# A change to a kernel

A Trainium2 kernel in raw Bass. Each change is traced through the code before it is run; then its result is given, and at the end why.

## The inputs

From the reference program:

~~~python
kernel_name = 'mk_conv_seq_d2_conv_nhwc768_r4_295d19'
~~~

The reference program's inputs, by name, type and shape:

~~~text
x: float32 [1, 48, 48, 192]
L0_conv_qkv_w: float32 [192, 576]
L0_conv_qkv_b: float32 [576]
L0_conv_proj_w: float32 [192, 192]
L0_conv_proj_b: float32 [192]
L0_conv_rel_pos_h: float32 [95, 16]
L0_conv_rel_pos_w: float32 [95, 16]
L0_conv_ln1_g: float32 [192]
L0_conv_ln1_b: float32 [192]
L0_conv_ln2_g: float32 [192]
L0_conv_ln2_b: float32 [192]
L0_conv_mlp_w1: float32 [192, 768]
L0_conv_mlp_b1: float32 [768]
L0_conv_mlp_w2: float32 [768, 192]
L0_conv_mlp_b2: float32 [192]
L1_conv_g1: float32 [192]
L1_conv_be1: float32 [192]
L1_conv_g2: float32 [192]
L1_conv_be2: float32 [192]
L1_conv_w1: float32 [8, 24, 24, 2]
L1_conv_b1: float32 [8, 24, 2]
L1_conv_w2: float32 [8, 24, 24, 2]
L1_conv_b2: float32 [8, 24, 2]
L1_conv_fc1_w: float32 [192, 768]
L1_conv_fc1_b: float32 [768]
L1_conv_fc2_w: float32 [768, 192]
L1_conv_fc2_b: float32 [192]
~~~

## The kernel

This version passes the check below. Parts that the changes do not touch are left out, as marked.

~~~python
from contextlib import ExitStack
import concourse.bass as bass
from concourse import mybir
F32 = mybir.dt.float32
F16 = mybir.dt.float16
ALU = mybir.AluOpType
ACT = mybir.ActivationFunctionType
AX = mybir.AxisListType.X
ds = bass.ds
S = 48
N = S * S
C = 192
C2 = C // 2
NH = 12
HD = C // NH
SCALE = HD ** -0.5
T = 96
NT = N // T
CT = 4
NC = NT // CT
CW = CT * T
HID = 4 * C
HM = HID // 128
KT = N // 128
QW = 2 * CW
NQ = N // QW
STEPS = NQ * KT
GS = STEPS // NQ
MP = 5
MW = 464
GT = KT // NQ
GU = GT * MP
LEAD = 15
H3 = 3
OR = 6
OT = S // OR
KF = S // 2 + 1
NB = 8
BS = C // NB
R3 = S // 3
NV = 9
QR = 3 * HD + 4 * R3
LAM = 0.01
KG = 5
G = KF // KG
EPS = 1e-5
WS = 256.0
def rounds(eng, count, body):
    body(0)
    with eng.Fori(1, count) as c:
        body(c)
def chunks(eng, body):
    body(0, True)
    body(1, True)
    with eng.Fori(2, NC - 1) as c:
        body(c, True)
    body(NC - 1, False)
def wait_used(eng, sem, count):
    if not (isinstance(count, int) and count <= 0):
        eng.wait_ge(sem, count)
def norm_chunk(dve, nc, src, stats, mv, rstd, dst, sem, n, dst_free, beside_root=lambda: None):
    dve.nop(nofuse=True)
    for t in range(CT):
        ins = nc.vector.bn_stats(stats[:, t, :], src[:, t, :])
    ins.then_inc(sem["stats"], 1)
    dve.wait_ge(sem["stats"], n + 1)
# ... lines 67 to 70 left out
    dve.wait_ge(sem["mean"], n + 1)
    nc.vector.tensor_scalar(rstd[:, 0, :], mv[:, :, 1], EPS, None, ALU.add).then_inc(sem["var"], 1)
    beside_root()
    dve.wait_ge(sem["rstd"], n + 1)
# ... lines 75 to 79 left out
def norm_root(pool, nc, rstd, sem, n):
    pool.wait_ge(sem["var"], n + 1)
    nc.gpsimd.tensor_tensor(rstd[:, 1, :], rstd[:, 0, :], rstd[:, 2, :], ALU.pow).then_inc(sem["rstd"], 1)
def build(nc, d, out):
    ctx = ExitStack()
    with ctx:
        def sb(name, shape, dt=F32, where=ctx):
            return where.enter_context(nc.sbuf_tensor(name, shape, dt))
        def sem(name):
            return ctx.enter_context(nc.semaphore(name))
        def norm_sems(name):
            return {k: sem(f"{name}_{k}") for k in ("stats", "mean", "var", "rstd", "out")}
        kq_d = nc.dram_tensor("kq_d", (2, 2, C, N), F16).ap()
        qw_d = nc.dram_tensor("qw_d", (2, C, N), F16).ap()
        rel_d = nc.dram_tensor("rel_d", (2, NH, S, 2, N), F16).ap()
        m_d = nc.dram_tensor("m_d", (2, QW), F16).ap()
        u1_d = nc.dram_tensor("u1_d", (S, 2, KF, C), F32).ap()
        u2_d = nc.dram_tensor("u2_d", (S, 2, KF, C), F32).ap()
        attn = sb("attn", [T, NT, C])
        v_all = sb("v_all", [128, NH, KT, HD])
        w_qkv = sb("w_qkv", [C2 + 1, 2, 3 * C])
        w_proj = sb("w_proj", [C2, 2, C])
# ... lines 102 to 173 left out
        ps = ctx.enter_context(nc.psum_tensor("ps", [128, 8, 512], F32))
# ... lines 175 to 210 left out
        c_in = [sem("c_in0"), sem("c_in1")]
        k_in = [sem("k_in0"), sem("k_in1")]
        qv_in = [sem("qv_in0"), sem("qv_in1")]
# ... lines 214 to 270 left out
        NCONST = [0]
        FIRST = 16 * 5
        def load(eng, dst, src):
            eng.dma_start(dst, src, allow_slow_non_contiguous=True).then_inc(consts, 16)
            NCONST[0] += 16
        def load_weights(eng):
            load(eng, w_proj[:, :, :], d["L0_conv_proj_w"].rearrange("(k p) n -> p k n", p=C2))
            for i, bu in enumerate(("L0_conv_mlp_b1", "L1_conv_fc1_b")):
                load(eng, b_up[i][:, :], d[bu].rearrange("(m p) -> p m", p=128))
            load(eng, gain[1][:, :], d["L0_conv_ln2_g"].rearrange("(k p) -> p k", p=C2))
            load(eng, shift[1][:, :], d["L0_conv_ln2_b"].rearrange("(k p) -> p k", p=C2))
            load(eng, gain[2][:, :], d["L1_conv_g2"].rearrange("(k p) -> p k", p=C2))
            load(eng, shift[2][:, :], d["L1_conv_be2"].rearrange("(k p) -> p k", p=C2))
            for i, nm in enumerate(("L0_conv_proj_b", "L0_conv_mlp_b2", "L1_conv_g1", "L1_conv_be1", "L1_conv_fc2_b")):
                load(eng, rows[:, i, :], d[nm].rearrange("(o c) -> o c", o=1).to_broadcast([T, C]))
        def load_transforms(eng):
            load(eng, dft_w[:, :], d["c_dft_w"])
            load(eng, idft_w[:, :], d["c_idft_w"])
            load(eng, dft_h[:, :, :], d["c_dft_h"])
            load(eng, f_b1[:, :, :].rearrange("p r k -> p (r k)"), d["f_b1"].rearrange("r (k p) -> p (r k)", p=C2))
            for r in range(2):
                load(eng, f_b2[r * S:(r + 1) * S, :], d["f_b2"][r:r + 1, :].to_broadcast([S, C]))
        def load_filters(eng, layer):
            eng.wait_ge(fw_zero, 1)
            for b in range(NB):
                p0 = (b % 4) * BS
                load(eng, f_w[p0:p0 + BS, layer, b // 4, :, p0:p0 + BS],
                     d["f_w"][layer, :, b].rearrange("r k o -> k r o"))
        def wait_consts(eng):
            eng.wait_ge(consts, ALL_CONSTS)
        ALL_CONSTS = 16 * (1 + 4 + 2 + 5 + 3 + 1 + 2 + 2 * NB)
        assert GU * 6 == 2 * GS * 5
        GROUP_K = LEAD % 5 + 5
        STORES = (16 * 4, 16 * 2)
# ... lines 305 to 317 left out
        def chunk_of(x, c):
            return x[:, ds(c, 1), :, :, :].rearrange("p o k l t -> p (o k) l t")
        def is_at(n, head):
            return isinstance(n, int) and n == head
        def units_of(n):
            return units(is_at(n, 0), is_at(n, NH - 1))
        def flat(n):
            return [u for x in range(2 * STEPS) for u in units_of(n)[x]]
        before = [("max", 0, k) for k in range(GU)] + [("max", 1, k) for k in range(LEAD)]
        before.insert(GU + GROUP_K, ("mt", 0, 0))
        U_HEAD = len(flat(1))
        U_ALL = len(before) + len(flat(0)) + (NH - 2) * U_HEAD + len(flat(NH - 1)) + 1
        PAIRS = STEPS // 2
        def units_before(n):
            return len(before) + (0 if is_at(n, 0) else n * U_HEAD - 1)
        def units_to(n, kind, group):
            return units_before(n) + [u[:2] for u in flat(n)].index((kind, group)) + 1
        FREE_BANK = 2
        def ring_slot(n, p, u):
            if is_at(n, NH - 1) and flat(n)[u][:2] == ("out", 1):
                return FREE_BANK
            return (len(before) + (0 if is_at(n, 0) else p * U_HEAD - 1) + u) % RING
        def s4(p, s):
            return (p * STEPS + s) % 4
        RING = 3
        assert U_HEAD % RING == 0 and MW * (MP - 1) < N <= MW * MP <= 512 * MP
        POOL_TILES = 4
        AT_SLOT, PROJECT_SLOT, NORM_SLOT = 64, 72, 92
        def operand_tiles(s, i):
            b = 2 * (i % 4)
            if s % 2 == 0:
                o = [x[:, :, i * OR * S:(i + 1) * OR * S].rearrange("p n (b y) -> p b n y", b=2) for x in stage[s % 2]]
                return o, ps[0:2 * S, b:b + 2, 0:9 * S].rearrange("p b (n y) -> p b n y", n=H3)
            o = [x[:, :, :].rearrange("p n (h w) -> p (n h) w", w=S)[:, :, i * OR:(i + 1) * OR]
                 .rearrange("p x (b y) -> p x b y", b=2) for x in stage[s % 2]]
            return o, ps[0:2 * S, b:b + 2, 0:9 * S].rearrange("p b (y x) -> p x b y", y=3)
        @block.sync
        def _(sp):
            def load_x(c):
                wait_used(sp, ln1["out"], c - 1)
                sp.dma_start(xin2[c % 2][:, :, :], x_t[:, c * CT:(c + 1) * CT, :]).then_inc(x_in[c % 2], 16)
            def load_q96(k, c2):
                cols = slice(2 * c2 * CW, 2 * (c2 + 1) * CW)
                for r, part in enumerate((0, 1, 0)):
                    src = (kq_d[1, part], qw_d[part])[k][:, cols].rearrange("(x m) t -> m x t", m=2 * HD)
                    dst = q96[k][2 * HD * r:2 * HD * (r + 1), :, :, cols].rearrange("p g i t -> p (g i) t")
                    sp.dma_start(dst, src).then_inc(qw_in if k else qh_in[c2], 16)
            def load_q_rows(c2):
                for c in (2 * c2, 2 * c2 + 1):
                    sp.wait_ge(kq_out[c % 2], 64 * (c // 2 + 1))
                load_q96(0, c2)
            def load_q_columns(c2):
                for c in (2 * c2, 2 * c2 + 1):
                    sp.wait_ge(kqw_out[c % 2], 32 * (c // 2 + 1))
                load_q96(1, c2)
            def first(dst, src):
                sp.dma_start(dst, src, allow_slow_non_contiguous=True).then_inc(first_in, 16)
# ... lines 375 to 400 left out
            def load_c(n, p):
                parts = [(qc[0:HD, p, :], kq_d[1, 0:1, ds(n * HD, HD), :]),
                         (kc[0:HD, p, :], kq_d[0, 0:1, ds(n * HD, HD), :])]
                for ab in range(2):
                    parts.append((qc[HD + ab * S:HD + (ab + 1) * S, p, :], rel_d[ab, ds(n, 1), :, 0, :]))
                for dst, src in parts:
                    sp.dma_start(dst, src.rearrange("o p t -> (o p) t")).then_inc(c_in[p], 16)
            def load_k(n, p):
                for r, part in enumerate((0, 0, 1)):
                    sp.dma_start(ka[r * HD:(r + 1) * HD, p, :],
                                 kq_d[0, part:part + 1, ds(n * HD, HD), :].rearrange("o p t -> (o p) t"))\
                      .then_inc(k_in[p], 16)
            def load_qv(n, q, b):
                def rows(ab, i):
                    return rel_d[ab, ds(n, 1), i * R3:(i + 1) * R3, :, q * QW:(q + 1) * QW]\
                        .rearrange("o r h t -> (r h) o t").to_broadcast([2 * R3, 3, QW])
# ... lines 417 to 426 left out
                for dst, src in parts:
                    sp.dma_start(dst, src).then_inc(qv_in[b], 16)
            def m_through_dram(n, p, q, count):
                b = (p + q) % 2
                sp.wait_ge(unit_ok, count)
                sp.dma_start(m_d[b].rearrange("(k t) -> k t", t=128), mneg[:, :]).then_inc(m_out, 16)
                sp.wait_ge(m_out, 16 * (n * NQ + q + 1))
                sp.dma_start(qv[QR:QR + 1, b, :, :],
                             m_d[b:b + 1, :].unsqueeze(1).to_broadcast([1, NV, QW])).then_inc(qv_in[b], 16)
            def period(n, p):
                last = is_at(n, NH - 1)
                for q in range(1, NQ):
                    wait_used(sp, s_ps, n * STEPS + (q - 1) * GS)
                    load_qv(n, q, (p + q) % 2)
                    if q == 1 and not last:
                        load_k(n + 1, 1 - p)
                    m_through_dram(n, p, q, units_to(n, "mt", q))
                    if is_at(n, 0) and q == 1:
                        load_weights(sp)
                    if is_at(n, 0) and q == 2:
                        load_transforms(sp)
                    if is_at(n, 1):
                        load_filters(sp, q - 1)
                if last:
                    return
                if not is_at(n, NH - 2):
                    load_c(n + 2, p)
                sp.wait_ge(s_ps, n * STEPS + (NQ - 1) * GS)
                load_qv(n + 1, 0, 1 - p)
                m_through_dram(n + 1, 1 - p, 0, units_to(n, "mt", NQ))
            def store_rel(s, cols):
                heads = rel_d[s % 2, 2 * H3 * (s // 2):2 * H3 * (s // 2 + 1)]
                for hl in range(2):
                    sp.dma_start(heads[:, :, hl, cols].rearrange("(i e) r t -> (e r) i t", e=2),
                                 stage[s % 2][hl][:, :, cols]).then_inc(q_out[s % 2], 16)
            for s in range(4):
# ... lines 463 to 468 left out
                if s % 2 == 0:
                    for half in range(2):
                        sp.wait_ge(op_lo, s * OT + (half + 1) * OT // 2)
                        store_rel(s, slice(half * N // 2, (half + 1) * N // 2))
                else:
                    sp.wait_ge(op_lo, (s + 1) * OT)
                    store_rel(s, slice(0, N))
# ... lines 476 to 478 left out
                    for h in range(2):
                        r = 3 * HD + 2 * R3 * k + h
                        sp.dma_start(ka[r:r + 2 * R3 - 1:2, p, :], d["c_onehot"][(2 * k + h) * R3:(2 * k + h + 1) * R3, :])\
                          .then_inc(onehot_in[0], 16)
                sp.dma_start(ka[QR:QR + 1, p, :], d["c_onehot"][4 * R3:4 * R3 + 1, :]).then_inc(onehot_in[0], 16)
            load_k(0, 0)
            load_qv(0, 0, 0)
            m_through_dram(0, 0, 0, before.index(("mt", 0, 0)) + 1)
            load_c(1, 1)
            for i, (up, dn) in enumerate((("L0_conv_mlp_w1", "L0_conv_mlp_w2"), ("L1_conv_fc1_w", "L1_conv_fc2_w"))):
                sp.dma_start(w_up_f[i][:, :, :], d[up].rearrange("(k p) n -> p k n", p=C2)).then_inc(w_mlp_in, 16)
                sp.dma_start(w_dn_f[i][:, :, :], d[dn].rearrange("(k p) n -> p k n", p=128)).then_inc(w_mlp_in, 16)
            def two_periods(i):
                period(2 * i, 0)
                period(2 * i + 1, 1)
            rounds(sp, NH // 2 - 1, two_periods)
            period(NH - 2, 0)
            period(NH - 1, 1)
            def load_xr(c):
                wait_used(sp, xb_ok, c)
                sp.dma_start(xin[:, :, :], x_t[:, ds(c * CT, CT), :]).then_inc(xr_in, 16)
            u1_t = u1_d.rearrange("(t a) r k c -> (a r k) t c", a=2)
            u2_t = u2_d.rearrange("(t a) r k c -> (a r k) t c", a=2)
            def store_u1(c):
                sp.wait_ge(u_ok, c + 1)
                sp.dma_start(u1_t[:, ds(c * CT, CT), :], u_sb[:, :, :]).then_inc(u_out, 16)
            def block0(c, more):
                if more:
                    load_xr(c + 1)
                if not is_at(c, 0):
                    store_u1(c - 1)
            load_xr(0)
# ... lines 511 to 513 left out
            def f_load(g):
                for r in range(2):
                    sp.dma_start(f_in[r * S:(r + 1) * S, g % 2, :, :],
                                 u1_d[:, r, ds(g * KG, KG), :]).then_inc(f_in_ok[g % 2], 16)
            def f_store(g):
                sp.wait_ge(fu_ok, g + 1)
                for r in range(2):
                    sp.dma_start(u2_d[:, r, ds(g * KG, KG), :],
                                 f_u[r * S:(r + 1) * S, :, :]).then_inc(fu_out, 16)
# ... lines 523 to 530 left out
            def load_u2(c):
                wait_used(sp, iw_ps, c)
                sp.dma_start(u_sb[:, :, :], u2_t[:, ds(c * CT, CT), :]).then_inc(u2_in, 16)
            def store_out(c):
                sp.wait_ge(up1["sum"], c + 1)
                sp.dma_start(out_t[:, ds(c * CT, CT), :], y_sb[:, :, :]).then_inc(y_out, 16)
            def block1(c, more):
                if more:
                    load_u2(c + 1)
                if not is_at(c, 0):
                    store_out(c - 1)
            load_u2(0)
# ... lines 543 to 546 left out
        def _(pool):
# ... lines 548 to 555 left out
            def columns_first(c):
                wait_used(pool, kqw_out[c % 2], 32 * (c // 2))
                for i in range(2):
                    pool.wait_ge(kq_lo, 4 * c + 3 + i)
                    nc.gpsimd.tensor_copy(khlw[:, c % 2, i, :, :].rearrange("p l (w h) -> p l w h", w=S),
                                          khl[:, c % 2, 2 + i, :, :].rearrange("p l (h w) -> p l w h", w=S))\
                      .then_inc(qw_ok, 1)
# ... lines 563 to 578 left out
            def copy_v(n, p):
                nc.gpsimd.tensor_copy(v_ext[:, p, :, 0:HD],
                                      v_all[:, ds(n, 1), :, :].rearrange("p o j c -> p (o j) c")).then_inc(v_in, 1)
            copy_v(0, 0)
            copy_v(1, 1)
            pool.wait_ge(w_mlp_in, 64)
            for w in w_up_f + w_dn_f:
                nc.gpsimd.tensor_scalar(w[:, :, :], w[:, :, :], WS, None, ALU.mult).then_inc(w_scaled, 1)
            pool.wait_ge(w_scaled, 4)
            for i in range(2):
                for f, hi in ((w_up_f[i], w_up[i][:, :, 0, :]), (w_dn_f[i], w_dn[i][:, 0, :, :])):
                    nc.gpsimd.tensor_copy(hi, f[:, :, :]).then_inc(w_hi, 1)
            pool.wait_ge(w_hi, 4)
            for i in range(2):
                for f, hi, lo in ((w_up_f[i], w_up[i][:, :, 0, :], w_up[i][:, :, 1, :]),
                                  (w_dn_f[i], w_dn[i][:, 0, :, :], w_dn[i][:, 1, :, :])):
                    nc.gpsimd.tensor_tensor(lo, f[:, :, :], hi, ALU.subtract).then_inc(w_pair, 1)
            with pool.Fori(1, NH // 2) as i:
                for p in range(2):
                    pool.wait_ge(pv_ps, (2 * i + p - 1) * PAIRS)
                    copy_v(2 * i + p, p)
            wait_consts(pool)
            def lo_of_hidden(c, sems, tiles=range(HM)):
                for m in tiles:
                    pool.wait_ge(sems["hi"], c * HM + m + 1)
                    nc.gpsimd.tensor_tensor(hid[:, m, 1, :], hid_f[:, m, :], hid[:, m, 0, :],
                                            ALU.subtract).then_inc(sems["lo"], 1)
            def residual(c):
                pool.wait_ge(xr_in, 16 * (c + 1))
                wait_used(pool, x1_ok, c)
                nc.gpsimd.tensor_tensor(xb[:, :, :], xin[:, :, :],
                                        rows[:, 0:1, :].to_broadcast([T, CT, C]), ALU.add).then_inc(xb_ok, 1)
            def bias_into(c, row, norm, done):
                pool.wait_ge(norm["out"], c + 1)
                x1_c = x1[:, ds(c * CT, CT), :]
                nc.gpsimd.tensor_tensor(x1_c, x1_c, rows[:, row:row + 1, :].to_broadcast([T, CT, C]),
                                        ALU.add).then_inc(done, 1)
            def block0(c, more):
                if more:
                    residual(c + 1)
                lo_of_hidden(c, up0)
                if more:
                    norm_root(pool, nc, rstd, ln2, c + 1)
                if not is_at(c, 0):
                    skip(c - 1)
                if more:
                    bias_into(c + 1, 1, ln2, x1b_ok)
                norm_root(pool, nc, rstd, ln3, c)
            def skip(c):
                pool.wait_ge(h1_ok, c + 1)
                nc.gpsimd.tensor_tensor(r3[:, ds(c * CT, CT), :], h1[:, :, :], y_sb[:, :, :],
                                        ALU.add).then_inc(r3_ok, 1)
# ... lines 631 to 635 left out
            def block1(c, more):
                lo_of_hidden(c, up1, range(POOL_TILES))
                if more:
                    norm_root(pool, nc, rstd, ln4, c + 1)
                    bias_into(c + 1, 4, ln4, x3b_ok)
# ... lines 641 to 644 left out
        def _(act):
# ... lines 646 to 656 left out
            def in_key_order(x):
                return x.rearrange("p (j a b) -> p a j b", j=3, b=R3)
            def gain_bias(c):
                act.wait_ge(t1_ps, c + 1)
                wait_used(act, v_ps, c - 1)
                for k in range(2):
                    nc.scalar.activation(xnt[c % 2][0:C2, k, :], ps[0:C2, k, 0:CW], ACT.Identity,
                                         bias=shift[0][:, k:k + 1], scale=gain[0][:, k:k + 1])
                    nc.scalar.activation(in_key_order(xnk[c % 2][0:C2, k, :]),
                                         ps[0:C2, k, 0:CW].rearrange("p (a j b) -> p a j b", j=3, b=R3),
                                         ACT.Identity, bias=shift[0][:, k:k + 1],
                                         scale=gain[0][:, k:k + 1]).then_inc(xnt_ok, 1)
            gain_bias(0)
            def table_hi(i):
                act.wait_ge(rel_in, 240)
                nc.scalar.activation(rel_hi[i][:, :, :], rel[i][:, :, :], ACT.Copy).then_inc(rel_h16, 1)
            def table(i, e):
                act.wait_ge(rel_pair, i + 1)
                act.wait_ge(halves, 2)
                nc.scalar.activation(stat[i][:, :, e * S:(e + 1) * S], rel_hi[i][:, :, :], ACT.Copy,
                                     scale=half_of[:, e:e + 1]).then_inc(stat_done, 1)
# ... lines 678 to 700 left out
            def attn_chunk(c):
                wait_used(act, at_ps, c)
                nc.scalar.activation(at_c[:, :, :], attn[:, ds(c * CT, CT), :], ACT.Copy).then_inc(at_ok, 1)
            def attn_transposed(c, bank=4):
                act.wait_ge(at_ps, c + 1)
                wait_used(act, pr_ps, c)
                nc.scalar.activation(at_t[:, :, :], ps[0:C2, bank:bank + 2, 0:CW], ACT.Copy).then_inc(att_ok, 1)
            def norm_transposed(c, i, ps_sem, done, bank=4):
                act.wait_ge(ps_sem, c + 1)
                wait_used(act, x_lo, c + i * NC)
                for k in range(2):
                    nc.scalar.activation(xnt_f[:, k, :], ps[0:C2, bank + k, 0:CW], ACT.Identity,
                                         bias=shift[1 + i][:, k:k + 1], scale=gain[1 + i][:, k:k + 1])\
                      .then_inc(done, 1)
                act.wait_ge(done, 2 * c + 2)
                nc.scalar.activation(chunk_of(xnt_all, c)[:, :, 0, :], xnt_f[:, :, :], ACT.Copy).then_inc(x_hi, 1)
            def period(n, p):
                for s in range(STEPS):
                    act.wait_ge(s_ps, n * STEPS + s + 1)
                    if not (is_at(n, 0) and s < 4):
                        act.wait_ge(pv_ps, n * PAIRS + (s - 4) // 2 + 1)
                    nc.scalar.activation(prob[:, s4(p, s), :].rearrange("p (a b) -> p a b", a=2),
                                         ps[:, 3 + 2 * (s % 2):5 + 2 * (s % 2), 0:CW],
                                         ACT.Exp).then_inc(p_ok, 1)
                    if s == 1 and not is_at(n, 0):
                        out_group(n - 1, 1 - p, NQ - 1)
                    elif s % GS == 1 and s > 1:
                        out_group(n, p, s // GS - 1)
                    if is_at(n, NH - 1):
                        if s == AT_SLOT // 2 - 3:
                            act.wait_ge(unit_ok, units_to(n, "out", 0))
                            attn_chunk(0)
                        if s == AT_SLOT // 2 + 1:
                            attn_transposed(0, 0)
                        if s == NORM_SLOT // 2 + 1:
                            norm_transposed(0, 0, t2_ps, xn2_ok, 0)
            def out_group(n, p, q):
                par = (NQ * p + q) % 2
                act.wait_ge(pv_ps, n * PAIRS + (q + 1) * (GS // 2))
                if q == 2:
                    act.wait_ge(unit_ps, units_to(n, "out", 0))
                elif q == 1 and not is_at(n, 0):
                    act.wait_ge(unit_ps, units_to(n, "out", -1))
                elif q == 0 and not is_at(n, 0):
                    act.wait_ge(unit_ps, units_to(n - 1, "out", 1))
                nc.scalar.activation(o_sb[:, par, :], ps[:, 7, 0:CW], ACT.Copy).then_inc(o_ok, 1)
            period(0, 0)
            period(1, 1)
            with act.Fori(1, NH // 2 - 1) as i:
                period(2 * i, 0)
                period(2 * i + 1, 1)
            wait_consts(act)
            nc.scalar.activation(f_wn[:, :, :], f_w[:, 0, :, 1, :], ACT.Copy, scale=-1.0).then_inc(fw_neg, 1)
            period(NH - 2, 0)
            period(NH - 1, 1)
            out_group(NH - 1, 1, NQ - 1)
            def gelus(c, i, sems, between):
                wait_used(act, sems["lo"], c * HM)
                def hi(m):
                    act.wait_ge(sems["act"], c * HM + m + 1)
                    nc.scalar.activation(hid[:, m, 0, :], hid_f[:, m, :], ACT.Copy).then_inc(sems["hi"], 1)
                for m in range(HM):
                    if m == 2:
                        between()
# ... lines 765 to 772 left out
            def spectrum(c):
                act.wait_ge(fw_ps, c + 1)
                wait_used(act, u_out, 16 * c)
                nc.scalar.activation(u_sb[:, :, :].rearrange("p (a b) c -> p a (b c)", a=2),
                                     ps[0:4 * KF, 6:8, 0:2 * C], ACT.Copy).then_inc(u_ok, 1)
            def block0(c, more):
                if more:
                    if is_at(c, 1):
                        act.wait_ge(unit_ok, U_ALL)
                    attn_chunk(c + 1)
                gelus(c, 0, up0, lambda: attn_transposed(c + 1) if more else None)
                if not is_at(c, 0):
                    spectrum(c - 1)
                if more:
                    norm_transposed(c + 1, 0, t2_ps, xn2_ok)
            chunks(act, block0)
            spectrum(NC - 1)
            def f_transformed(g):
                act.wait_ge(fh_ps, g + 1)
                wait_used(act, f1_ps, g)
                nc.scalar.activation(f_x[:, :, :, :, :].rearrange("p a k r h -> p a (k r h)"),
                                     ps[0:C2, 0:2, 0:KG * 2 * S], ACT.Copy).then_inc(fx_ok, 1)
            def f_inverse(g):
                act.wait_ge(fi_ps, g + 1)
                wait_used(act, fu_out, 32 * g)
                nc.scalar.activation(f_u[:, 0:4, :].rearrange("p (a b) c -> p a (b c)", a=2),
                                     ps[0:2 * S, 4:6, 0:2 * C], ACT.Copy)
                nc.scalar.activation(f_u[:, 4, :], ps[0:2 * S, 6, 0:C], ACT.Copy).then_inc(fu_ok, 1)
# ... lines 801 to 816 left out
            def block1(c, more):
                gelus(c, 1, up1, lambda: None)
                if more:
                    norm_transposed(c + 1, 1, t4_ps, xn4_ok)
# ... lines 821 to 823 left out
        def _(pe):
            def mm(o, l, r, start=True, stop=True):
                return nc.tensor.matmul(o, l, r, start=start, stop=stop)
            def mm_quarters(bank, w, l, r):
                for c in range(0, 128, 32):
                    ins = nc.tensor.matmul(ps[c:c + 32, bank, 0:w], l[:, c:c + 32], r, start=True, stop=True,
                                           tile_position=(0, c))
                return ins
            def transposes(src, bank):
                for k in range(2):
                    for t in range(CT):
                        ins = nc.tensor.transpose(ps[0:C2, bank + k, t * T:(t + 1) * T],
                                                  src[:, t, k * C2:(k + 1) * C2], ident[0:T, 0:T])
                return ins
            pe.wait_ge(first_in, FIRST)
            def transpose_chunk(c):
                pe.wait_ge(ln1["out"], c + 1)
                wait_used(pe, xnt_ok, 2 * c)
                transposes(xh2[c % 2], 0).then_inc(t1_ps, 1)
# ... lines 843 to 845 left out
            for c in range(NC):
# ... lines 847 to 849 left out
                for i in range(4):
                    wait_used(pe, kq_lo, 4 * (c - 1) + i + 1)
                    col = (C if i < 2 else 0) + (i % 2) * C2
                    xn = (xnk if i < 2 else xnt)[c % 2]
                    mm(ps[0:C2, 2 + i, 0:CW], w_qkv[0:C2, 0, col:col + C2], xn[0:C2, 0, :], stop=False)
                    mm(ps[0:C2, 2 + i, 0:CW], w_qkv[:, 1, col:col + C2], xn[:, 1, :],
# ... lines 856 to 866 left out
            def op_tile(s, i):
# ... lines 868 to 870 left out
                for j in range(OR):
                    r, bank = OR * i + j, ps[0:2 * S, 2 * (i % 4) + j // 3, 0:9 * S]
                    if s % 2 == 0:
                        x = q96[0][:, g, :, r * S:(r + 1) * S]
                        o = bank.rearrange("p (n y) -> p n y", n=H3)[:, :, (j % 3) * S:(j % 3 + 1) * S]
                    else:
                        x = q96[1][:, g, :, :].rearrange("p i (b w h) -> p (i b) w h", b=NC, w=S)[:, :, r, :]
                        o = bank.rearrange("p (y x z) -> p y x z", y=3, z=8)[:, j % 3, :, :]
                    ins = mm(o, stat[s % 2][:, r, :], x)
                ins.then_inc(op_ps, 1)
            for s in range(4):
                for i in range(OT):
                    if s == 0:
                        pe.wait_ge(qh_in[(OR * (i + 1) - 1) // 16], 48)
                    elif s == 1 and i == 0:
                        pe.wait_ge(qw_in, 48 * NC // 2)
                    op_tile(s, i)
            pe.wait_ge(op_lo, 4 * OT)
            pe.wait_ge(onehot_in[1], 32)
            def ring_unit(n, p, unit, count, slot):
                kind, group, k = unit
                other = group // NQ % 2 if group > 0 else 0
                hp, q = (p + other) % 2, group % NQ
                if kind == "max" and q == 0 and k == 0:
                    pe.wait_ge(c_in[hp], 64 * (heads_like(n, p) + 1 + (p if other else 0)))
                if not (isinstance(count, int) and count < RING):
                    ends = is_at(n, NH - 1) and kind == "out" and group > 0
                    pe.wait_ge(unit_ok, count - (0 if ends else RING - 1))
                if kind == "max":
                    qt, w = q * GT + k // MP, k % MP * MW
                    end = min(w + MW, N)
                    mm_quarters(slot, end - w, qc[0:HD + 2 * S, hp, qt * 128:(qt + 1) * 128],
                                kc[0:HD + 2 * S, hp, w:end]).then_inc(unit_ps, 1)
                elif kind == "mt":
                    pe.wait_ge(mx_red, n * NQ + group + 1)
                    nc.tensor.matmul(ps[0:GT, slot, 0:128], mx[:, q * GT:(q + 1) * GT], ident[:, :],
                                     start=True, stop=True, tile_position=(0, 0)).then_inc(unit_ps, 1)
                else:
                    pe.wait_ge(o_ok, n * NQ + group + 1)
                    for t in range(CT):
                        for c in range(0, T, 32):
                            ins = nc.tensor.matmul(ps[c:c + 32, slot, t * 2 * (HD + 1):(t + 1) * 2 * (HD + 1)],
                                                   o_sb[:, (NQ * p + group) % 2, t * T + c:t * T + c + 32],
                                                   sel[:, :, :].rearrange("p h c -> p (h c)"), start=True,
                                                   stop=True, tile_position=(0, c))
                    ins.then_inc(unit_ps, 1)
            def attn_transposed(c, bank=4):
                pe.wait_ge(at_ok, c + 1)
                wait_used(pe, xn2_ok, 2 * c)
                transposes(at_c, bank).then_inc(at_ps, 1)
            def project(c, bank=6):
                pe.wait_ge(att_ok, c + 1)
                for t in range(CT):
                    for k in range(2):
                        ins = mm(ps[0:T, bank + t // 2, (t % 2) * C:(t % 2 + 1) * C],
                                 at_t[:, k, t * T:(t + 1) * T], w_proj[:, k, :], start=(k == 0), stop=(k == 1))
                ins.then_inc(pr_ps, 1)
            def norm_transposed(c, norm, done, bank=4):
                pe.wait_ge(norm["out"], c + 1)
                transposes(xh2[0], bank).then_inc(done, 1)
            def heads_like(n, p):
                return half[0] if half[0] is not None else n // 2
            half = [None]
            for u, unit in enumerate(before):
                ring_unit(0, 0, unit, u, u % RING)
            pe.wait_ge(v_one, 1)
            pe.wait_ge(onehot_in[0], 160)
            pe.wait_ge(sel_in, 16)
            def scores(n, p, s, j):
                k0, q = (s % GS) * 128, s // GS
                if j == 0 and (s >= 2 or not is_at(n, 0)):
                    pe.wait_ge(p_ok, n * STEPS + s - 1)
                v = (2 - s % GS // 6) * 3 + 2 - s % 3
                if s % GS == 0 and j == 0:
                    pe.wait_ge(qv_in[(p + q) % 2], 160 * (3 * heads_like(n, p) + (3 * p + q) // 2 + 1))
                ins = mm_quarters(3 + 2 * (s % 2) + j, CW, ka[0:QR + 1, p, k0:k0 + 128],
                                  qv[0:QR + 1, (p + q) % 2, v, j * CW:(j + 1) * CW])
                if j == 1:
                    ins.then_inc(s_ps, 1)
            def values(n, p, s):
                q = s // GS
                pe.wait_ge(p_ok, n * STEPS + s + 2)
                if s % GS == 0 and not (is_at(n, 0) and q == 0):
                    pe.wait_ge(o_ok, n * NQ + q)
                for e in range(2):
                    for j in range(2):
                        r = 32 * (2 * e + j)
                        ins = nc.tensor.matmul(ps[r:r + 32, 7, 0:CW], v_ext[:, p, (s + e) % GS, :],
                                               prob[:, s4(p, s + e), j * CW:(j + 1) * CW],
                                               start=(s % GS == 0), stop=(s % GS == GS - 2),
                                               tile_position=(0, r))
                ins.then_inc(pv_ps, 1)
            def period(n, p):
                at, u = units_of(n), 0
                pe.wait_ge(k_in[p], 48 * (heads_like(n, p) + 1))
                def slot_units(x):
                    nonlocal u
                    if is_at(n, NH - 1):
                        if x == AT_SLOT:
                            pe.wait_ge(unit_ok, units_before(n) + u)
                            attn_transposed(0, 0)
                        if x == PROJECT_SLOT:
                            project(0, 0)
                        if x == NORM_SLOT:
                            pe.wait_ge(x1_ok, 1)
                            norm_transposed(0, ln2, t2_ps, 0)
                    for unit in at[x]:
                        ring_unit(n, p, unit, units_before(n) + u, ring_slot(n, p, u))
                        u += 1
                for s in range(0, STEPS, 2):
                    scores(n, p, s, 0)
                    scores(n, p, s, 1)
                    slot_units(2 * s)
                    scores(n, p, s + 1, 0)
                    slot_units(2 * s + 1)
                    scores(n, p, s + 1, 1)
                    slot_units(2 * s + 2)
                    if s == 0 and not is_at(n, 0):
                        values(n - 1, 1 - p, STEPS - 2)
                    if s == 0:
                        pe.wait_ge(v_in, n + 1)
                    else:
                        values(n, p, s - 2)
                    slot_units(2 * s + 3)
            period(0, 0)
            period(1, 1)
            with pe.Fori(1, NH // 2 - 1) as i:
                half[0] = i
                period(2 * i, 0)
                period(2 * i + 1, 1)
            half[0] = None
            wait_consts(pe)
            period(NH - 2, 0)
            period(NH - 1, 1)
            values(NH - 1, 1, STEPS - 2)
            def up(c, i, sems, before_tile):
                x = chunk_of(xnt_all, c)
                def hi_products(m):
                    wait_used(pe, sems["act"], c * HM + m - 1 if m > 1 or not is_at(c, 0) else 0)
                    for k in range(2):
                        for part in range(2):
                            mm(ps[:, m % 2, 0:CW], w_up[i][:, k, part, m * 128:(m + 1) * 128], x[:, k, 0, :],
                               start=(k == 0 and part == 0), stop=False)
                def lo_products(m):
                    for k in range(2):
                        ins = mm(ps[:, m % 2, 0:CW], w_up[i][:, k, 0, m * 128:(m + 1) * 128], x[:, k, 1, :],
                                 start=False, stop=(k == 1))
                    ins.then_inc(sems["up_ps"], 1)
# ... lines 1019 to 1029 left out
            def down(c, i, sems, half_way):
                def hi_products(t, tiles):
                    for m in tiles:
                        for part in range(2):
                            mm(down_tile(t), hid[:, m, 0, t * T:(t + 1) * T], w_dn[i][:, part, m, :],
                               start=(m == 0 and part == 0), stop=False)
                def lo_products(t):
                    for m in range(HM):
                        ins = mm(down_tile(t), hid[:, m, 1, t * T:(t + 1) * T], w_dn[i][:, 0, m, :],
                                 start=False, stop=(m == HM - 1))
                    return ins
                def down_tile(t):
                    return ps[0:T, 2 + t // 2, (t % 2) * C:(t % 2 + 1) * C]
                pe.wait_ge(sems["hi"], (c + 1) * HM - 1)
                wait_used(pe, sems["sum"], c)
# ... lines 1045 to 1057 left out
            def dft(c):
                pe.wait_ge(h1_ok, c + 1)
                for j in range(2):
                    ins = mm(ps[0:4 * KF, 6 + j, 0:2 * C], dft_w[:, :],
                             h1[:, 2 * j:2 * j + 2, :].rearrange("p t c -> p (t c)"))
                ins.then_inc(fw_ps, 1)
            def block0(c, more):
                def project_next():
                    if is_at(c, 0):
                        ring_unit(NH - 1, 1, ("out", NQ - 1, 0), U_ALL - 1, FREE_BANK)
                    wait_used(pe, u_ok, c - 1)
                    project(c + 1)
# ... lines 1070 to 1083 left out
            def transform(g):
                pe.wait_ge(f_in_ok[g % 2], 32 * (g // 2 + 1))
                wait_used(pe, fx_ok, g)
                for k in range(2):
                    for f in range(KG):
                        ins = mm(ps[0:C2, k, f * 2 * S:(f + 1) * 2 * S], f_in[:, g % 2, f, k * C2:(k + 1) * C2],
                                 dft_h[:, 0, :])
                ins.then_inc(fh_ps, 1)
            def layer1(g):
                pe.wait_ge(fx_ok, g + 1)
                wait_used(pe, fa_ok, g)
                for k in range(2):
                    for r in range(2):
                        o = ps[0:C2, 2 + k, r * KG * S:(r + 1) * KG * S].rearrange("p (k h) -> p k h", h=S)
                        w_r, w_i = f_w[:, 0, k, 0, :], f_w[:, 0, k, 1, :]
                        mm(o, w_r, f_x[:, k, :, r, :], stop=False)
                        ins = mm(o, f_wn[:, k, :] if r == 0 else w_i, f_x[:, k, :, 1 - r, :], start=False)
                ins.then_inc(f1_ps, 1)
            def layer2(g):
                pe.wait_ge(fr_ok, g + 1)
                wait_used(pe, fu_ok, g)
                for f in range(KG):
                    for k in range(2):
                        o = ps[0:2 * S, 4 + f // 2, (f % 2) * C + k * C2:(f % 2) * C + (k + 1) * C2]
                        mm(o, f_a[:, k, f, :, :].rearrange("p r h -> p (r h)"), f_w[:, 1, k, 0, :], stop=False)
                        ins = mm(o, f_r[:, k, f, :, :].rearrange("p r h -> p (r h)"), f_w[:, 1, k, 1, :],
                                 start=False)
                ins.then_inc(f2_ps, 1)
            def inverse(g):
                pe.wait_ge(fo_ok, g + 1)
                for j in range(-(-KG // 2)):
                    w = min(2, KG - 2 * j)
                    ins = mm(ps[0:2 * S, 4 + j, 0:w * C], dft_h[:, 1, :],
                             f_o[:, 2 * j:2 * j + w, :].rearrange("p f c -> p (f c)"))
                ins.then_inc(fi_ps, 1)
# ... lines 1119 to 1130 left out
            def inverse_w(c):
                pe.wait_ge(u2_in, 16 * (c + 1))
                wait_used(pe, x3_ok, c)
                for j in range(2):
                    ins = mm(ps[0:T, 6 + j, 0:2 * C], idft_w[:, :],
                             u_sb[:, 2 * j:2 * j + 2, :].rearrange("p t c -> p (t c)"))
                ins.then_inc(iw_ps, 1)
            def block1(c, more):
                up(c, 1, up1, {2: lambda: inverse_w(c + 1)} if more else {})
                down(c, 1, up1, lambda: norm_transposed(c + 1, ln4, t4_ps) if more else None)
# ... lines 1141 to 1145 left out
        def _(dve):
            def norm1(c):
                dve.wait_ge(x_in[c % 2], 16 * (c // 2 + 1))
                norm_chunk(dve, nc, xin2[c % 2], stats, mv, rstd, xh2[c % 2], ln1, c,
                           lambda: wait_used(dve, t1_ps, c - 1))
            norm1(0)
            norm1(1)
            def table_parts(i):
                dve.wait_ge(rel_h16, i + 1)
                dve.wait_ge(halves, 1)
                nc.vector.scalar_tensor_tensor(out=rel_hi[i][:, :, :], in0=rel_hi[i][:, :, :],
                                               scalar=mask[:, 2:3], in1=rel[i][:, :, :],
                                               op0=ALU.mult, op1=ALU.add).then_inc(rel_pair, 1)
# ... lines 1159 to 1182 left out
            def lo_of_input(c, i):
                dve.wait_ge(x_hi, i * NC + c + 1)
                x = chunk_of(xnt_all, c)
                nc.vector.tensor_tensor(x[:, :, 1, :], xnt_f[:, :, :], x[:, :, 0, :], ALU.subtract).then_inc(x_lo, 1)
            def projected(c, bank=6):
                dve.wait_ge(pr_ps, c + 1)
                dve.wait_ge(xb_ok, c + 1)
                x1_c = x1[:, ds(c * CT, CT), :]
                nc.vector.tensor_tensor(x1_c.rearrange("p (a b) c -> p a (b c)", a=2), ps[0:T, bank:bank + 2, 0:2 * C],
                                        xb[:, :, :].rearrange("p (a b) c -> p a (b c)", a=2),
                                        ALU.add).then_inc(x1_ok, 1)
                dve.wait_ge(x1_ok, c + 1)
                norm_chunk(dve, nc, x1_c, stats, mv, rstd, xh2[0], ln2, c,
                           lambda: wait_used(dve, t2_ps, c))
            def ring_unit(n, p, unit, count, slot):
                kind, group, k = unit
                q = group % NQ
                dve.wait_ge(unit_ps, count + 1)
                if kind == "max":
                    if k == 0:
                        wait_used(dve, mx_red, 0 if is_at(n, 0) and group < NQ else n * NQ + group - 2)
                    nc.vector.tensor_reduce(mx_p[:, q * GT + k // MP, k % MP:k % MP + 1], ps[:, slot, 0:min(MW, N - k % MP * MW)], AX,
                                            ALU.max).then_inc(unit_ok, 1)
                    if k == GU - 1:
                        dve.wait_ge(unit_ok, count + 1)
                        nc.vector.tensor_reduce(mx[:, q * GT:(q + 1) * GT], mx_p[:, q * GT:(q + 1) * GT, :], AX,
                                                ALU.max).then_inc(mx_red, 1)
                elif kind == "mt":
                    if not (is_at(n, 0) and group == 0):
                        dve.wait_ge(m_out, 16 * (n * NQ + group))
                    nc.vector.tensor_scalar(mneg[:, :], ps[0:GT, slot, 0:128], -1.0, None,
                                            ALU.mult).then_inc(unit_ok, 1)
                else:
                    o = ps[0:T, slot, 0:2 * CT * (HD + 1)].rearrange("p (t h c) -> p h t c", h=2, c=HD + 1)
                    r = rden[:, :].rearrange("p (h t) -> p h t", h=2)
                    head = n - 1 if group < 0 else n
                    dve.wait_ge(unit_ok, count)
                    nc.vector.reciprocal(r, o[:, :, :, HD]).then_inc(den_ok, 1)
                    dve.wait_ge(den_ok, n * NQ + group + 1)
                    a = attn[:, 2 * CT * q:2 * CT * (q + 1), ds(head * HD, HD)]
                    nc.vector.tensor_tensor(a.rearrange("p (h t) c -> p h t c", h=2), o[:, :, :, 0:HD],
                                            r.unsqueeze(3).to_broadcast([T, 2, CT, HD]),
                                            ALU.mult).then_inc(unit_ok, 1)
            def period(n, p):
                for u, unit in enumerate(flat(n)):
                    if is_at(n, NH - 1) and unit[:2] == ("out", 1):
                        projected(0, 0)
                    ring_unit(n, p, unit, units_before(n) + u, ring_slot(n, p, u))
            for u, unit in enumerate(before):
                ring_unit(0, 0, unit, u, u % RING)
            period(0, 0)
            period(1, 1)
            with dve.Fori(1, NH // 2 - 1) as i:
                period(2 * i, 0)
                period(2 * i + 1, 1)
            period(NH - 2, 0)
            period(NH - 1, 1)
            lo_of_input(0, 0)
            ring_unit(NH - 1, 1, ("out", NQ - 1, 0), U_ALL - 1, FREE_BANK)
            wait_consts(dve)
            def mlp_sum(c, sems, res_ok, free):
                dve.wait_ge(sems["dn_ps"], c + 1)
                dve.wait_ge(res_ok, c + 1)
                free()
                nc.vector.scalar_tensor_tensor(out=y_sb[:, :, :].rearrange("p (a b) c -> p a (b c)", a=2),
                                               in0=ps[0:T, 2:4, 0:2 * C], scalar=1 / WS,
                                               in1=x1[:, ds(c * CT, CT), :].rearrange("p (a b) c -> p a (b c)", a=2),
                                               op0=ALU.mult, op1=ALU.add).then_inc(sems["sum"], 1)
            def block0(c, more):
# ... lines 1252 to 1255 left out
                dve.wait_ge(up0["sum"], c + 1)
                norm_chunk(dve, nc, y_sb, stats, mv, rstd, xh2[1], ln3, c, lambda: None)
                dve.wait_ge(ln3["out"], c + 1)
                wait_used(dve, fw_ps, c)
# ... lines 1260 to 1266 left out
            for g in range(G):
                dve.wait_ge(fa_ok, g + 1)
                wait_used(dve, f2_ps, g)
                nc.vector.tensor_scalar(f_r[:, :, :, 0, :], f_a[:, :, :, 1, :], -1.0, None, ALU.mult)
                nc.vector.tensor_copy(f_r[:, :, :, 1, :], f_a[:, :, :, 0, :]).then_inc(fr_ok, 1)
                dve.wait_ge(f2_ps, g + 1)
# ... lines 1273 to 1282 left out
            def lo_of_hidden(c, tiles):
                for m in tiles:
                    dve.wait_ge(up1["hi"], c * HM + m + 1)
                    nc.vector.tensor_tensor(hid[:, m, 1, :], hid_f[:, m, :], hid[:, m, 0, :],
                                            ALU.subtract).then_inc(up1["lo"], 1)
            def inverse(c, beside_root):
                dve.wait_ge(iw_ps, c + 1)
                x3_c = x1[:, ds(c * CT, CT), :]
                nc.vector.tensor_tensor(x3_c.rearrange("p (a b) c -> p a (b c)", a=2), ps[0:T, 6:8, 0:2 * C],
                                        r3[:, ds(c * CT, CT), :].rearrange("p (a b) c -> p a (b c)", a=2),
                                        ALU.add).then_inc(x3_ok, 1)
                dve.wait_ge(x3_ok, c + 1)
                norm_chunk(dve, nc, x3_c, stats, mv, rstd, xh2[0], ln4, c,
                           lambda: wait_used(dve, t4_ps, c), beside_root)
                lo_of_input(c, 1)
            def block1(c, more):
                tiles = range(POOL_TILES, HM)
                if more:
                    inverse(c + 1, lambda: lo_of_hidden(c, tiles))
                else:
                    lo_of_hidden(c, tiles)
                mlp_sum(c, up1, x3b_ok, lambda: wait_used(dve, y_out, 16 * c))
# ... lines 1305 to 1307 left out
_FLAT = ("L0_conv_qkv_w", "L0_conv_proj_w", "L0_conv_proj_b", "L0_conv_ln1_g", "L0_conv_ln1_b", "L0_conv_ln2_g",
# ... lines 1309 to 1336 left out
    for half in range(2):
# ... lines 1338 to 1355 left out
def kernel(**inputs):
# ... lines 1357 to 1373 left out
    d = {k: nc.dram_tensor(f"in_{k}", a.shape, mybir.dt.from_np(a.dtype), kind="ExternalInput").ap()
         for k, a in arrays.items()}
    out = nc.dram_tensor("out_0", (N, C), F32, kind="ExternalOutput").ap()
# ... lines 1377 to 1380 left out
~~~

## The check

Each version is built for the chip and then run in the instruction-level simulator with its race detector on. The run must end, and the outputs must be finite and agree with the reference within bounds. A version can fail by a data race, a semaphore race, a deadlock, NaN or inf, wrong values, a read of memory that it has not written, or a refusal by the build. The simulator fills memory that was never written with NaN and refuses most reads of bytes that still belong to an earlier tile. The race detector takes semaphore waits and drains, with what follows from them, as order. Queue order serves between TensorE's matmuls and transposes, except in the row-tile case below; on another engine it does not order a compute instruction's write after an earlier compute instruction's read, whatever the distance. It also counts as data races, when nothing orders them, two engines on one PSUM bank and 32-partition quadrant, reads included; two matmuls from different row tiles of one tiling mode into one bank and quadrant; and two Pool instructions in which different Q7 cores both read or both write the same 16 partitions, the cores being counted from each operand's start partition. A wait on an engine's compute instruction covers its earlier compute instructions. Most reads of SBUF or PSUM bytes last written under another tensor's name are refused, padding included.

## Change 1, to the kernel above

~~~diff
--- before.py
+++ after.py
@@ -45,10 +45,6 @@
 G = KF // KG
 EPS = 1e-5
 WS = 256.0
-def rounds(eng, count, body):
-    body(0)
-    with eng.Fori(1, count) as c:
-        body(c)
 def chunks(eng, body):
     body(0, True)
     body(1, True)
@@ -491,7 +487,8 @@
             def two_periods(i):
                 period(2 * i, 0)
                 period(2 * i + 1, 1)
-            rounds(sp, NH // 2 - 1, two_periods)
+            for i in range(NH // 2 - 1):
+                two_periods(i)
             period(NH - 2, 0)
             period(NH - 1, 1)
             def load_xr(c):
@@ -593,7 +590,7 @@
                 for f, hi, lo in ((w_up_f[i], w_up[i][:, :, 0, :], w_up[i][:, :, 1, :]),
                                   (w_dn_f[i], w_dn[i][:, 0, :, :], w_dn[i][:, 1, :, :])):
                     nc.gpsimd.tensor_tensor(lo, f[:, :, :], hi, ALU.subtract).then_inc(w_pair, 1)
-            with pool.Fori(1, NH // 2) as i:
+            for i in range(1, NH // 2):
                 for p in range(2):
                     pool.wait_ge(pv_ps, (2 * i + p - 1) * PAIRS)
                     copy_v(2 * i + p, p)
@@ -746,7 +743,7 @@
                 nc.scalar.activation(o_sb[:, par, :], ps[:, 7, 0:CW], ACT.Copy).then_inc(o_ok, 1)
             period(0, 0)
             period(1, 1)
-            with act.Fori(1, NH // 2 - 1) as i:
+            for i in range(1, NH // 2 - 1):
                 period(2 * i, 0)
                 period(2 * i + 1, 1)
             wait_consts(act)
@@ -892,7 +889,7 @@
                 other = group // NQ % 2 if group > 0 else 0
                 hp, q = (p + other) % 2, group % NQ
                 if kind == "max" and q == 0 and k == 0:
-                    pe.wait_ge(c_in[hp], 64 * (heads_like(n, p) + 1 + (p if other else 0)))
+                    pe.wait_ge(c_in[hp], 64 * (n // 2 + 1 + (p if other else 0)))
                 if not (isinstance(count, int) and count < RING):
                     ends = is_at(n, NH - 1) and kind == "out" and group > 0
                     pe.wait_ge(unit_ok, count - (0 if ends else RING - 1))
@@ -928,9 +925,6 @@
             def norm_transposed(c, norm, done, bank=4):
                 pe.wait_ge(norm["out"], c + 1)
                 transposes(xh2[0], bank).then_inc(done, 1)
-            def heads_like(n, p):
-                return half[0] if half[0] is not None else n // 2
-            half = [None]
             for u, unit in enumerate(before):
                 ring_unit(0, 0, unit, u, u % RING)
             pe.wait_ge(v_one, 1)
@@ -942,7 +936,7 @@
                     pe.wait_ge(p_ok, n * STEPS + s - 1)
                 v = (2 - s % GS // 6) * 3 + 2 - s % 3
                 if s % GS == 0 and j == 0:
-                    pe.wait_ge(qv_in[(p + q) % 2], 160 * (3 * heads_like(n, p) + (3 * p + q) // 2 + 1))
+                    pe.wait_ge(qv_in[(p + q) % 2], 160 * (3 * n // 2 + (3 * p + q) // 2 + 1))
                 ins = mm_quarters(3 + 2 * (s % 2) + j, CW, ka[0:QR + 1, p, k0:k0 + 128],
                                   qv[0:QR + 1, (p + q) % 2, v, j * CW:(j + 1) * CW])
                 if j == 1:
@@ -962,7 +956,7 @@
                 ins.then_inc(pv_ps, 1)
             def period(n, p):
                 at, u = units_of(n), 0
-                pe.wait_ge(k_in[p], 48 * (heads_like(n, p) + 1))
+                pe.wait_ge(k_in[p], 48 * (n // 2 + 1))
                 def slot_units(x):
                     nonlocal u
                     if is_at(n, NH - 1):
@@ -994,11 +988,9 @@
                     slot_units(2 * s + 3)
             period(0, 0)
             period(1, 1)
-            with pe.Fori(1, NH // 2 - 1) as i:
-                half[0] = i
+            for i in range(1, NH // 2 - 1):
                 period(2 * i, 0)
                 period(2 * i + 1, 1)
-            half[0] = None
             wait_consts(pe)
             period(NH - 2, 0)
             period(NH - 1, 1)
@@ -1232,7 +1224,7 @@
                 ring_unit(0, 0, unit, u, u % RING)
             period(0, 0)
             period(1, 1)
-            with dve.Fori(1, NH // 2 - 1) as i:
+            for i in range(1, NH // 2 - 1):
                 period(2 * i, 0)
                 period(2 * i + 1, 1)
             period(NH - 2, 0)
~~~

### Trace

1. The diff, hunk by hunk.
- `rounds` is removed; its only printed user is the sync block.
- Sync: `two_periods(i)` runs in a Python loop for i = 0..4, so n = 0..9 is an int. Touches `s_ps`, `unit_ok`, `m_out`, `c_in`, `k_in`, `qv_in`, `consts`, `fw_zero`.
- Pool: the `copy_v` loop is unrolled for i = 1..5; touches `pv_ps`, `v_in`, `v_ext`.
- ScalarE: the period loop is unrolled for i = 1..4.
- PE `ring_unit`: the `c_in[hp]` wait uses `n // 2`.
- PE: `heads_like` and `half` are removed.
- PE `scores`: the `qv_in` wait uses `3 * n // 2` where `3 * heads_like(n, p)` stood.
- PE `period`: the `k_in[p]` wait uses `n // 2`.
- PE: the period loop is unrolled and the `half[0]` assignments go.
- VectorE: the period loop is unrolled for i = 1..4.

2. Constants. N = 2304, KT = 18, CW = 384, QW = 768, NQ = 3, STEPS = 54, GS = 18, NH = 12. Sync, ScalarE, PE and VectorE call `period(2 * i, 0)` and `period(2 * i + 1, 1)`, so p = n % 2 throughout. The old `heads_like` gave i inside the loop and `n // 2` outside it. For n = 2i and n = 2i + 1, `n // 2` is i, so the two agree.

3. Do int values of n switch on branches that were off? `is_at(n, head)` needs an int, and it is tested against 0, 1, NH - 2 = 10 and NH - 1 = 11. On sync, `rounds` already ran `body(0)` with an int, so `load_weights`, `load_transforms` and `load_filters` ran at n = 0 and 1, and they still do. The newly unrolled n = 2..9 match none of the four values, so `NCONST` and `ALL_CONSTS` are untouched. On ScalarE, PE and VectorE the unrolled range is also 2..9. `units` is partly left out; its arguments `is_at(n, 0)` and `is_at(n, NH - 1)` stay False for these heads.

4. Do `wait_used` or the ring test now drop a wait? `wait_used` skips only an int count <= 0. On sync, `n * STEPS + (q - 1) * GS` is 108 at n = 2, q = 1. On VectorE, `n * NQ + group - 2` is 4 at n = 2, group = 0, and a "max" group is not negative in the printed use. In `ring_unit`, `count < RING` fails because `before` alone holds GU + LEAD + 1 = 30 + 15 + 1 = 46 units. Every wait emitted before is still emitted.

5. The `c_in` and `k_in` waits. `64 * (n // 2 + 1 + ...)` and `48 * (n // 2 + 1)` put `n // 2` alone, so by step 2 the values are unchanged. For `k_in[1]` at n = 3 this gives 96, which is `load_k(1, 1)` plus `load_k(3, 1)` at three DMAs of 16 each. Both hunks are equivalent to the old code.

6. The `qv_in` wait. Python reads `3 * n // 2` as `(3 * n) // 2`, whereas the old value was `3 * (n // 2)`. Even n: n = 0 gives 0 and 0, n = 2 gives 3 and 3, n = 10 gives 15 and 15. Odd n: n = 1 gives 1 against 0, n = 3 gives 4 against 3, n = 11 gives 16 against 15. On every odd head the wait is one unit of 160 higher than before.

7. What one unit is. The parts list of `load_qv` is partly left out. Each pair of `load_qv` and `m_through_dram` fills buffer b = (p + q) % 2 once, and the old wait counts fills at 160 each. The sync order of fills is (0,0) to b0, (0,1) to b1, (0,2) to b0, (1,0) to b1, (1,1) to b0, (1,2) to b1, (2,0) to b0. The old multiplier at (1,0) is 0 + 3 // 2 + 1 = 2, and (1,0) is the second fill of b1. At (1,1) it is 0 + 2 + 1 = 3, the third fill of b0. At (1,2) it is 0 + 2 + 1 = 3, the third fill of b1. The old formula matches the fill count in each case.

8. Head 0 under the new formula. The multipliers are 1, 1, 2 for q = 0, 1, 2, as before, so `period(0, 0)` on PE runs through and leaves `s_ps` at 54.

9. Head 1, s = 0, j = 0. The new wait is `qv_in[1] >= 160 * (1 + 1 + 1)` = 480. The fills (0,1) and (1,0) bring `qv_in[1]` to 320. Can a third fill of b1 arrive without PE moving? In sync's `period(1, 1)`, q = 1 waits for `s_ps >= 1 * 54 + 0` = 54, which is met, and `load_qv(1, 1, 0)` fills b0, incrementing `qv_in[0]`. The third fill of b1 is `load_qv(1, 2, 1)` at q = 2, behind `wait_used(sp, s_ps, n * STEPS + (q - 1) * GS)` = 54 + 18 = 72.

10. Who raises `s_ps`? The printed increment is `ins.then_inc(s_ps, 1)` in `scores` at j == 1, on PE. The values 55..72 come from head 1's steps 0..17, which stand in PE's stream behind the wait for 480. Sync is held even earlier: `m_through_dram(1, 1, 1, units_to(1, "mt", 1))` waits on `unit_ok` for a unit in `flat(1)`, which VectorE handles only after `unit_ps` from PE's `slot_units` in `period(1, 1)`, also behind the same wait. PE needs sync's q = 2 load and sync needs PE's head 1 work, so the cycle is closed on every schedule. The Trainium skill, Debugging Trainium Hangs, names an unsatisfiable set of semaphore waits as a usual cause of a hang.

11. Does anything go wrong before the stall? A higher wait lets nothing run early. `values(0, 0, STEPS - 2)` lies inside `period(1, 1)` after the blocked `scores`, so it is never issued. ScalarE stops at `act.wait_ge(s_ps, 55)` and VectorE stops on `unit_ps`. The instructions up to this point belong to heads 0 and 1, which were unrolled in the old version too, with identical waits apart from the one changed.

12. The remaining places. Pool's first trip waits for `pv_ps >= (2 + 0 - 1) * 27` = 27 and its last for (10 + 1 - 1) * 27 = 270, as before; `ds(n, 1)` takes ints already in `copy_v(0, 0)`. The 27th increment is the call not issued in step 11, so Pool stops there as well. No tensor, operand or PSUM bank is added, so there is no space sum. The streams grow by eight unrolled periods per engine; the Trainium skill does not say that an instruction count limits the build.

13. Weighing. The unrolling and the `c_in` and `k_in` rewrites keep all values. The `qv_in` rewrite asks for one fill too many on odd heads, and at n = 1, q = 0 that fill depends on PE passing the wait. This stall is certain and comes before any output is written, so wrong values cannot be met first. A build refusal over code size is only a remote possibility. The forecast is a deadlock, with PE at `qv_in[1] >= 480` and the semaphore stuck at 320.

Verdict before the run: it deadlocks (chance of passing: 2 in 100).

### Result

The version deadlocked.

~~~text
DeadlockException: Deadlock detected!
simulate(): machine quiescent with 60 timeline(s) still parked — deadlock:
  core 0 I-1582: parked on SemWait { wait: SyncWait { sync_type: semaphore, id: 161, ant_name: Some("s_ps"), wait_mode: sem_ge_imm, wait_value: Some(55), wait_reg: None }, receive_overhead_ns: 4 }
  core 0 I-19935: parked on SemWait { wait: SyncWait { sync_type: semaphore, id: 157, ant_name: Some("unit_ps"), wait_mode: sem_ge_imm, wait_value: Some(142), wait_reg: None }, receive_overhead_ns: 7 }
[cut]
~~~

## Trying a fix

Steps 6 and 9 found this fault. The cut message fits them: `s_ps` at 55 is ScalarE's first wait of head 1, and `unit_ps` at 142 is likely VectorE's first unit there. The repair needs `n // 2` grouped before the multiplication by 3.

~~~diff
--- before.py
+++ after.py
@@ -937,5 +937,5 @@
                 v = (2 - s % GS // 6) * 3 + 2 - s % 3
                 if s % GS == 0 and j == 0:
-                    pe.wait_ge(qv_in[(p + q) % 2], 160 * (3 * n // 2 + (3 * p + q) // 2 + 1))
+                    pe.wait_ge(qv_in[(p + q) % 2], 160 * (3 * (n // 2) + (3 * p + q) // 2 + 1))
                 ins = mm_quarters(3 + 2 * (s % 2) + j, CW, ka[0:QR + 1, p, k0:k0 + 128],
                                   qv[0:QR + 1, (p + q) % 2, v, j * CW:(j + 1) * CW])
~~~

At head 1, q = 0 the wait falls from 480 to 320, which the fills (0,1) and (1,0) supply; every head regains its old count. The `c_in` and `k_in` waits hold `n // 2` alone and need no change. The parentheses add no instruction or memory. What remains is a fault hidden by the stall: the longer unrolled streams, or a left-out line that treats an int head differently. Both are unlikely. Chance of passing: 95 in 100.

The patched version passed the check.

The run confirms the regrouped `qv_in` wait: the stall is gone and no second fault showed. Neither the longer unrolled streams nor a left-out line, the two hidden risks that the forecast named, caused a fault. The simulator passed it; it was not run on a chip. The patch cures the fault, adds no order beyond the old count, and gives up no part of the change. The reading of `unit_ps` 142 as VectorE's first unit of head 1 guessed at left-out lines.

## Why change 1 failed

The rule that decides the case comes from the code: a wait may count only increments that do not depend on passing it. Before the change, `heads_like` returned the halved head as one value, so the multiplication by 3 could not come before the halving. A chip would hang too (not run): the Trainium skill, Debugging Trainium Hangs, lists unsatisfiable semaphore waits as a cause of hangs.

The trace in hindsight. Steps 6, 9 and 10 decided it. One side remark is false: step 12 says the streams grow by eight periods per engine, but the old loop body already held two of them, so sync, ScalarE, PE and VectorE gain six each, and Pool's unrolled loop holds `copy_v` calls, not periods. The verdict does not rest on that remark. Step 7 rested on the left-out parts list of `load_qv` and took 160 per fill from the old wait. Step 3 rested on the left-out `units` through its arguments only, and step 4 assumed that a "max" group is not negative. The parked wait on `s_ps` confirms step 11's account of ScalarE. The patched version keeps the unrolled loops and builds, which settles the doubt in step 13 about a build refusal over code size. It also keeps the `c_in` and `k_in` waits as the change wrote them, which agrees with step 5.

To carry over. When a helper call inside a semaphore count is replaced by its expression, check the operator precedence (`3 * n // 2` against `3 * (n // 2)`) and recompute the wait value for an odd and an even index against the producer's number of increments.
